# A change to a kernel

A Trainium2 kernel in raw Bass. Each change is traced through the code before it is run; then its result is given, and at the end why.

## The inputs

From the reference program:

~~~python
kernel_name = 'mk_recurrent_d2_jaxref_r8_a46f0c'
~~~

The reference program's inputs, by name, type and shape:

~~~text
L0_attn_hidden_states: float32 [8, 512, 256]
L0_attn_Wq: float32 [256, 2048]
L0_attn_Wk: float32 [256, 1024]
L0_attn_Wv: float32 [256, 1024]
L0_attn_Wg: float32 [256, 8]
L0_attn_Wc: float32 [2048, 256]
L0_attn_bc: float32 [256]
L0_ffn_Wr: float32 [32, 256]
L0_ffn_br: float32 [32]
L0_ffn_W1: float32 [32, 128, 256]
L0_ffn_W2: float32 [32, 256, 128]
L0_ffn_Ws1: float32 [256, 256]
L0_ffn_Ws2: float32 [256, 256]
L1_attn_Wu: float32 [256, 256]
L1_attn_bu: float32 [256]
L1_attn_Wv: float32 [256, 256]
L1_attn_bv: float32 [256]
L1_attn_Wg1: float32 [64, 256]
L1_attn_bg1: float32 [64]
L1_attn_Wg2: float32 [256, 64]
L1_attn_bg2: float32 [256]
L1_attn_conv_w: float32 [256, 1, 3]
L1_attn_conv_b: float32 [256]
L1_ffn_w_router: float32 [256, 16]
L1_ffn_we1: float32 [16, 256, 128]
L1_ffn_we3: float32 [16, 256, 128]
L1_ffn_we2: float32 [16, 128, 256]
L1_ffn_ws1: float32 [256, 512]
L1_ffn_ws3: float32 [256, 512]
L1_ffn_ws2: float32 [512, 256]
~~~

## The kernel

This version passes the check below. Parts that the changes do not touch are left out, as marked.

~~~python
from contextlib import ExitStack, contextmanager
import concourse.bass as bass
from concourse import mybir
F32 = mybir.dt.float32
F32R = mybir.dt.float32r
ALU = mybir.AluOpType
ACT = mybir.ActivationFunctionType
AX_X = mybir.AxisListType.X
P = 128
NB, T, D = 8, 512, 256
KC = D // P
TT = T // P
NT = NB * TT
HKV, REP, DH = 8, 2, 128
E0, TOP0, G0, TOPG0 = 32, 6, 8, 4
SHARED0 = 2
SCALE0 = 2.5
E1, TOP1 = 16, 4
SHARED1 = 4
# ... lines 20 to 34 left out
GROUP = 4
# ... lines 36 to 42 left out
        self.sem, self.per = sem, per
    def prime(self, engine, left=0):
        engine.sem_inc(self.sem, 2 * self.per - left)
    def __call__(self, i, k=None):
        return self.sem, i * self.per + (2 * self.per + (self.per if k is None else k))
class Space:
    def __init__(self, nc, ctx, tag):
        self.nc, self.ctx, self.tag, self.sems = nc, ctx, tag, []
    def sb(self, name, shape, dt=F32):
        return self.ctx.enter_context(self.nc.sbuf_tensor(f"{self.tag}_{name}", shape, dt))
    def ps(self, name, shape):
        return self.ctx.enter_context(self.nc.psum_tensor(f"{self.tag}_{name}", shape, F32))
    def sem(self, name):
        self.sems.append(self.ctx.enter_context(self.nc.semaphore(f"{self.tag}_{name}")))
        return self.sems[-1]
    @contextmanager
    def block(self):
        with self.nc.Block() as block:
            yield block
        for sem in self.sems:
            self.nc.gpsimd.sem_clear(sem)
    def steps(self, name, per):
        return Steps(self.sem(name), per)
# ... lines 66 to 69 left out
def constants(nc, c):
    with ExitStack() as ctx:
        s = Space(nc, ctx, "cst")
        filled, shaped = s.sem("filled"), s.sem("shaped")
        block = ctx.enter_context(s.block())
        @block.gpsimd
        def _(pool):
            pool.memset(c.mean[:, :], 1.0 / D)
            pool.memset(c.ones[:, :], 1.0)
            pool.memset(c.ones_r[:, :].bitcast(F32), 1.0)
            pool.memset(c.eps_ln[:, :], EPS_LN)
            pool.memset(c.eps_norm[:, :], EPS_NORM)
            pool.memset(c.ident[:, :], 0.0).then_inc(filled, 1)
            pool.memset(c.upto[:, :], 1.0).then_inc(filled, 1)
            pool.wait_ge(filled, 2)
            pool.affine_select(out=c.ident[:, :], in_=c.ident[:, :], compare_op=ALU.not_equal, fill=1.0,
                               base=0, pattern=[[-1, P]], channel_multiplier=1).then_inc(shaped, 1)
# ... lines 87 to 96 stand in the diff
        rstd = s.sb("rstd", [P, 2, T])
        newt = s.sb("newt", [P, T])
        lgt = s.sb("lgt", [P, 2, T])
        rw = s.sb("rw", [P, KC, P])
        rw_hi = s.sb("rw_hi", [P, KC, P], F32R)
        rw_lo = s.sb("rw_lo", [P, KC, P], F32R)
        mean_ps = s.ps("mean", [P, 2, T])
# ... lines 104 to 107 left out
        x_loaded = [s.steps(f"x_loaded{q}", 16) for q in range(2)]
        mean_ready = s.steps("mean_ready", 1)
        centred = s.steps("centred", KC)
# ... lines 111 to 115 left out
        normed = s.steps("normed", KC)
        hi_ready = s.steps("hi_ready", KC)
        lo_ready = s.steps("lo_ready", KC)
        log_ready = s.steps("log_ready", 1)
# ... lines 120 to 189 stand in the diff
                pe.wait_ge(*newton(i - 2))
                for k in range(KC):
                    mm = pe.matmul(var_ps[:, par], c.mean[:, :], sq[:, par, k], start=(k == 0), stop=(k == KC - 1))
                mm.then_inc(var_ready.sem, 1)
            def log_product(i, pair, par):
                pe.wait_ge(rw_split, 2)
                pe.wait_ge(*hi_ready(i))
                pe.wait_ge(*lo_ready(i))
                pe.wait_ge(*log_out(i - 2))
                for k in range(KC):
# ... lines 200 to 233 stand in the diff
                dve.tensor_tensor(newt[:, :], rstd[:, par], rstd[:, par], ALU.mult).then_inc(newton.sem, 1)
                dve.wait_ge(*newton(i, 1))
                dve.scalar_tensor_tensor(out=newt[:, :], in0=var_ps[:, par], scalar=EPS_LN, in1=newt[:, :],
                                         op0=ALU.add, op1=ALU.mult).then_inc(newton.sem, 1)
                dve.wait_ge(*newton(i, 2))
                dve.tensor_scalar(newt[:, :], newt[:, :], -0.5, 1.5, ALU.mult, ALU.add).then_inc(newton.sem, 1)
                dve.wait_ge(*newton(i, 3))
                dve.tensor_tensor(rstd[:, par], rstd[:, par], newt[:, :], ALU.mult).then_inc(newton.sem, 1)
# ... lines 242 to 244 left out
                for k in range(KC):
                    dve.tensor_tensor(xn[:, par, k], xc[:, par, k], rstd[:, par], ALU.mult).then_inc(normed.sem, 1)
            def take_logits(i, pair, par):
                dve.wait_ge(*tok_ready(i))
# ... lines 249 to 292 stand in the diff
            def copy_logits(i, pair, par):
# ... lines 294 to 318 stand in the diff
    def __call__(self, instruction):
        self.n += 1
        instruction.then_inc(self.sem, 1)
        self.engine.wait_ge(self.sem, self.n)
        return self.n
def decay_logs(nc, c, logits, g_rows):
    with ExitStack() as ctx:
        s = Space(nc, ctx, "dec")
# ... lines 327 to 329 left out
        before = s.sb("before", [P, NB, TT, HKV])
# ... lines 331 to 335 left out
        absz_ready, u_ready, log_ready, sums_ready, g_ready, turned, stored = (
            s.sem(n) for n in ("absz_ready", "u_ready", "log_ready", "sums_ready", "g_ready", "turned", "stored"))
        steps = s.sem("dve_steps")
        block = ctx.enter_context(s.block())
        @block.vector
        def _(dve):
# ... lines 342 to 344 left out
            dve.scalar_tensor_tensor(out=absz[:, :], in0=z[:, :], scalar=-1.0, in1=z[:, :],
                                     op0=ALU.mult, op1=ALU.max).then_inc(absz_ready, 1)
# ... lines 347 to 372 left out
        def _(act):
            act.preload_act_table_set("natural_log_exp_and_others")
            act.wait_ge(absz_ready, 1)
            act.activation(u[:, :], absz[:, :], ACT.Exp, scale=-1.0).then_inc(u_ready, 1)
        @block.tensor
        def _(pe):
            pe.wait_ge(log_ready, 1)
            pe.matmul(cum_ps[:, :, :, :].rearrange("p b j h -> p (b j h)"), c.upto[:, :], logg[:, :],
                      start=True, stop=True).then_inc(sums_ready, 1)
            pe.matmul(tot_ps[:, :, :, :].rearrange("p b j h -> p (b j h)"), c.ones[:, :], logg[:, :],
                      start=True, stop=True).then_inc(sums_ready, 1)
            pe.wait_ge(g_ready, 1)
            for half in range(2):
                mm = pe.transpose(turn_ps[:, half], g[:, :, :, :].rearrange("p b h j -> p (b h j)")[:, half * P:(half + 1) * P],
                                  c.ident[:, :])
            mm.then_inc(turned, 1)
        @block.sync
        def _(sp):
            sp.wait_ge(g_ready, 2)
            sp.dma_start(g_rows.rearrange("r (j t) -> (r j) t", t=P).rearrange("(a p) t -> p a t", p=P), g_t[:, :, :])\
              .then_inc(stored, 16)
            sp.wait_ge(stored, 16)
# ... lines 395 to 409 left out
def route0(nc, c, logits, bias_row, gates):
    with ExitStack() as ctx:
        s = Space(nc, ctx, "rt0")
        GS = E0 // G0
        bias = s.sb("bias", [P, E0])
        score = s.sb("score", [P, NT, E0])
        pair = s.sb("pair", [P, NT * G0, 6])
# ... lines 417 to 423 left out
        norm = s.sb("norm", [P, NT])
        g_t = s.sb("g_t", [P, NB, P])
        turn_ps = s.ps("turn", [P, NB, P])
        loaded, logit_ready, score_ready, gates_ready, turned, g_t_ready, stored = (
            s.sem(n) for n in ("loaded", "logit_ready", "score_ready", "gates_ready", "turned", "g_t_ready", "stored"))
        steps = s.sem("dve_steps")
        block = ctx.enter_context(s.block())
        @block.scalar
        def _(act):
            act.wait_ge(logit_ready, 1)
            act.activation(score[:, :, :], weight[:, :, :], ACT.Sigmoid).then_inc(score_ready, 1)
# ... lines 435 to 463 left out
        def _(pe):
            pe.wait_ge(gates_ready, 1)
            for b in range(NB):
                mm = pe.transpose(turn_ps[:, b], weight[:, b * TT:(b + 1) * TT].rearrange("p n e -> p (n e)"), c.ident[:, :])
            mm.then_inc(turned, 1)
        @block.sync
        def _(sp):
            sp.dma_start(bias[:, :], bias_row.to_broadcast([P, E0])).then_inc(loaded, 16)
            sp.dma_start(gates[E0:E0 + SHARED0, :].rearrange("e (n t) -> (e n) t", t=P), c.ones[0:SHARED0 * NT, :])\
              .then_inc(stored, 16)
            sp.wait_ge(g_t_ready, 1)
            store_gates(sp, gates, g_t, E0, TT, stored)
            sp.wait_ge(stored, 16 * (1 + TT))
def attention(nc, c, weights, g_rows):
    TILES = len(BANKS)
    with ExitStack() as ctx:
# ... lines 480 to 501 left out
        norm_ps = s.ps("norm", [P, T])
# ... lines 503 to 507 left out
        g_loaded = s.steps("g_loaded", 16)
# ... lines 509 to 523 left out
        summed = s.steps("summed", REP)
        logged = s.steps("logged", REP)
        inv_raw = s.steps("inv_raw", REP)
        fixed = s.steps("fixed", 3 * REP)
# ... lines 528 to 530 left out
        added = s.steps("added", KC)
        block = ctx.enter_context(s.block())
        def col(w, par, part, k=0):
# ... lines 534 to 539 left out
        def walk(engine, unit):
            with engine.Fori(0, HKV // 2) as pair:
                for par in range(2):
                    i0 = pair * (2 * NB) + par * NB
                    unit(i0, 0, par, pair, (i0 + 1, 1, par), (i0 - 1, NB - 1, 1 - par))
                    with engine.Fori(1, NB - 1) as b:
                        unit(i0 + b, b, par, pair, (i0 + b + 1, b + 1, par), (i0 + b - 1, b - 1, par))
                    unit(i0 + (NB - 1), NB - 1, par, pair, (i0 + NB, 0, 1 - par), (i0 + (NB - 2), NB - 2, par))
        LAST = HKV * NB - 1
# ... lines 549 to 555 left out
        def _(sp):
            w_loaded.prime(sp, left=-16 * (NB - 2))
            g_loaded.prime(sp)
            def load_w(h, b):
                sp.wait_ge(*w_ready(h, b - 1))
                sp.dma_start(w_raw[:, :], weights[h, :, bass.ds((b - 1) * W_SLICE, W_SLICE)]).then_inc(w_loaded.sem, 16)
            def load_g(i, b, h):
                sp.wait_ge(*decay_raw(i - 1))
                sp.dma_start(g_all[:, :], g_rows[bass.ds(b * HKV + h, 1), :].to_broadcast([P, T])).then_inc(g_loaded.sem, 16)
            sp.dma_start(a[:, :, :].rearrange("p q n -> p (q n)")[:, 0:W_USED], weights[0, :, 0:W_USED]).then_inc(w0_loaded, 16)
            load_g(0, 0, 0)
            def unit(i, b, par, pair, nxt, prev):
                if middle(b):
                    load_w(pair * 2 + (par + 1), b)
                load_g(nxt[0], nxt[1], next_head(pair, par, nxt))
            walk(sp, unit)
# ... lines 572 to 707 left out
            def invert(i, q):
                act.wait_ge(*logged(i, q + 1))
                act.activation(inv[:, :], inv[:, :], ACT.Exp, scale=-1.0).then_inc(inv_raw.sem, 1)
# ... lines 711 to 746 left out
        def _(dve):
# ... lines 748 to 789 left out
            def add(i, b, chunk):
# ... lines 791 to 795 left out
            def unit(i, b, par, pair, nxt, prev):
# ... lines 797 to 823 left out
        def _(pool):
# ... lines 825 to 835 left out
            def y_low(i):
                pool.wait_ge(*y_hi_ready(i, 1))
                pool.tensor_tensor(y_lo[:, 0], y[:, :], y_hi[:, 0].bitcast(F32), ALU.subtract).then_inc(y_ready.sem, 1)
# ... lines 839 to 845 left out
            def apply_decay(i, q):
                if q == 0:
                    pool.wait_ge(*decay_ready(i))
                for tile, (lo, hi) in enumerate(BANKS):
                    n = q * TILES + tile
                    pool.wait_ge(*squared(i, n + 1))
                    pool.tensor_tensor(a[:, q, lo:hi], a[:, q, lo:hi], decay[:, lo:hi], ALU.mult)\
                        .then_inc(decayed.sem, 1)
            pool.wait_ge(w0_hi_ready, 1)
            pool.tensor_tensor(w_lo[:, 0, 0:W_USED], a[:, :, :].rearrange("p q n -> p (q n)")[:, 0:W_USED], w_hi[:, 0, 0:W_USED].bitcast(F32),
                               ALU.subtract).then_inc(w_ready.sem, NB - 2)
            mask(0)
            apply_decay(0, 0)
            def unit(i, b, par, pair, nxt, prev):
                apply_decay(i, 1)
                mask(nxt[0])
                y_low(i)
                if middle(b):
# ... lines 864 to 870 stand in the diff
    W_G = W_SL * (NB - 2)
    ZB = 4
    AHEAD = ZB // NZ
    with ExitStack() as ctx:
        s = Space(nc, ctx, tag)
# ... lines 876 to 882 stand in the diff
        h_hi = s.sb("h_hi", [P, GROUP, T], F32R)
        h_lo = s.sb("h_lo", [P, GROUP, T], F32R)
        z_ps = s.ps("z", [P, ZB, T])
# ... lines 886 to 889 left out
        w0_loaded = [s.sem(f"w0_loaded{e}") for e in range(GROUP)]
# ... lines 891 to 894 left out
        g_loaded = [s.steps(f"g_loaded{q}", 16) for q in range(2)]
        projected = s.steps("projected", GROUP)
        silu_ready = s.steps("silu_ready", GROUP)
        act_ready = s.steps("act_ready", GROUP)
        h_ready = s.steps("h_ready", GROUP)
        h_hi_ready = s.steps("h_hi_ready", GROUP)
# ... lines 901 to 906 stand in the diff
                i0 = g * NB
                unit(i0, g, 0, 0, 0, par, size, (i0 + 1, g, 1, par, size))
                with engine.Fori(0, NB // 2 - 1) as pair:
                    for sub in (1, 0):
                        b = pair * 2 + (2 - sub)
                        unit(i0 + b, g, b, pair + (1 - sub), sub, par, size, (i0 + b + 1, g, b + 1, par, size))
                        if split and not last:
                            split(g + 1, 1 - par, pair * 2 + (1 - sub), i0 - 1)
                unit(i0 + (NB - 1), g, NB - 1, NB // 2 - 1, 1, par, size, None if last else (i0 + NB, g + 1, 0, 1 - par, GROUP))
            with engine.Fori(0, n_full // 2) as two:
                for par in range(2):
# ... lines 918 to 923 stand in the diff
            for q in g_loaded:
                q.prime(sp)
            def load_w(g, par, part, last):
                sp.wait_ge(*w_ready(g, part))
                sp.dma_start(w_raw[:, :], weights[g, :, bass.ds(part * W_SL, W_SL)]).then_inc(w_loaded.sem, 16)
            def unit(i, g, b, pr, sub, par, size, nxt):
# ... lines 930 to 942 stand in the diff
            used.prime(pe)
            def project(i, b, par, e, inc, inc_before):
                pe.wait_ge(*(h_ready(i, (e - AHEAD + 1) * inc) if e >= AHEAD
                             else h_ready(i - 1, (GROUP // inc_before + e - AHEAD + 1) * inc_before) if inc_before < GROUP // AHEAD
                             else h_ready(i - 1, (e + 1) * inc_before)))
                for n in range(NZ):
                    for k in range(KC):
                        at = e * W_E + (n * KC + k) * P
                        mm = product3(pe, z_ps[:, (e * NZ + n) % ZB], w_hi[:, par, at:at + P], w_lo[:, par, at:at + P],
                                      c.xn_hi[:, b, k], c.xn_lo[:, b, k], k == 0, k == KC - 1)
                mm.then_inc(projected.sem, inc)
            def unit(i, g, b, pr, sub, par, size, nxt):
                inc = GROUP // size
                if nxt and isinstance(nxt[2], int) and nxt[2] == 0:
                    pe.wait_ge(*w_ready(nxt[1]))
                pe.wait_ge(*added(i - 2))
                for e in range(GROUP):
                    if nxt and e < nxt[4]:
                        project(nxt[0], nxt[2], nxt[3], e, GROUP // nxt[4], inc)
                    if e < size:
                        pe.wait_ge(*h_split(i, (e + 1) * inc))
                        for chunk in range(KC):
                            at = e * W_E + NZ * KC * P + chunk * P
                            mm = product3(pe, out_ps[:, sub, chunk], w_hi[:, par, at:at + P], w_lo[:, par, at:at + P],
                                          h_hi[:, e], h_lo[:, e], e == 0, e == size - 1)
                        mm.then_inc(used.sem, inc)
            for e in range(GROUP):
                pe.wait_ge(w0_ready, e + 1)
                project(0, 0, 0, e, 1, 1)
            walk(pe, unit)
        @block.scalar
        def _(act):
# ... lines 975 to 982 stand in the diff
                act.activation(w_hi[:, par, bass.ds(part * W_SL, W_SL)], w_raw[:, :], ACT.Copy).then_inc(w_hi_ready.sem, 1)
            def silu(i, e, inc):
                act.wait_ge(*projected(i, (e + 1) * inc))
                act.wait_ge(*(h_ready(i, (e - 1) * inc) if e >= 2 else h_ready(i - 1)))
                act.activation(act_gate[:, e % 2], z_ps[:, e * NZ % ZB], ACT.Silu).then_inc(silu_ready.sem, inc)
            def unit(i, g, b, pr, sub, par, size, nxt):
                inc = GROUP // size
                for e in range(size + 1):
                    if swiglu and e < size:
                        silu(i, e, inc)
                    if e >= 1:
# ... lines 994 to 1003 stand in the diff
                counter.prime(dve)
            added.prime(dve, left=KC)
            for e in range(GROUP):
                dve.wait_ge(w0_hi_ready, e + 1)
                dve.tensor_tensor(w_lo[:, 0, e * W_E:(e + 1) * W_E], w_first[:, e],
                                  w_hi[:, 0, e * W_E:(e + 1) * W_E].bitcast(F32), ALU.subtract).then_inc(w0_ready, 1)
            dve.memset(out_ps[:, 1], 0.0).then_inc(cleared_ps, 1)
            dve.wait_ge(cleared_ps, 1)
            def low(i, e, inc):
                dve.wait_ge(*h_hi_ready(i, (e + 1) * inc))
                dve.tensor_tensor(h_lo[:, e], h[:, e % 2], h_hi[:, e].bitcast(F32), ALU.subtract).then_inc(h_split.sem, inc)
            def add(i, b, sub):
                dve.wait_ge(*used(i))
                for chunk in range(KC):
                    dve.tensor_tensor(c.acc[:, b, chunk], c.acc[:, b, chunk], out_ps[:, sub, chunk], ALU.add).then_inc(added.sem, 1)
            def unit(i, g, b, pr, sub, par, size, nxt):
                inc = GROUP // size
                if not swiglu:
                    dve.wait_ge(*g_loaded[sub](g * (NB // 2) + pr))
                for e in range(size):
                    n = (e + 1) * inc
                    z = z_ps[:, (e * NZ + NZ - 1) % ZB]
                    if swiglu:
                        dve.wait_ge(*act_ready(i, n))
                    else:
                        dve.wait_ge(*projected(i, n))
                        dve.wait_ge(*(h_ready(i, n - 2 * inc) if e >= 2 else h_ready(i - 1)))
                        dve.scalar_tensor_tensor(out=act_gate[:, e % 2], in0=z, scalar=0.0, in1=gate[:, sub, e],
                                                 op0=ALU.max, op1=ALU.mult).then_inc(act_ready.sem, inc)
                        dve.wait_ge(*act_ready(i, n))
                    dve.wait_ge(*(h_split(i, n - 2 * inc) if e >= 2 else h_split(i - 1)))
                    dve.tensor_tensor(h[:, e % 2], act_gate[:, e % 2], z, ALU.mult).then_inc(h_ready.sem, inc)
                    if e >= 1:
                        low(i, e - 1, inc)
                low(i, size - 1, inc)
                dve.wait_ge(cleared, 1 if isinstance(b, int) and b == 0 else len(acc_parts))
                if isinstance(b, int):
# ... lines 1041 to 1048 stand in the diff
            if swiglu:
                act_ready.prime(pool)
            def split_w(g, par, part, last):
                pool.wait_ge(*w_hi_ready(g, part + 1))
                cols = bass.ds(part * W_SL, W_SL)
# ... lines 1054 to 1071 stand in the diff
        s = Space(nc, ctx, "rt1")
        shifted = s.sb("shifted", [P, NT, E1])
        prob = s.sb("prob", [P, NT, E1 + 8])
        top8 = s.sb("top8", [P, NT, 8])
        pick = s.sb("pick", [P, NT, E1 + 8])
        weight = s.sb("weight", [P, NT, E1])
# ... lines 1078 to 1081 left out
        shifted_ready, exp_ready, shared_ready, gates_ready, turned, g_t_ready, stored = (
            s.sem(n) for n in ("shifted_ready", "exp_ready", "shared_ready", "gates_ready", "turned", "g_t_ready", "stored"))
        steps = s.sem("dve_steps")
        block = ctx.enter_context(s.block())
        @block.scalar
        def _(act):
            act.preload_act_table_set("natural_log_exp_and_others")
            act.wait_ge(shifted_ready, 1)
            act.activation(weight[:, :, :], shifted[:, :, :], ACT.Exp).then_inc(exp_ready, 1)
        @block.gpsimd
        def _(pool):
            pool.memset(shared[:, :], 1.0 / (TOP1 + 1)).then_inc(shared_ready, 1)
        @block.vector
        def _(dve):
# ... lines 1096 to 1100 left out
            dve.tensor_tensor(shifted[:, :, :], logits[:, :, :], by_tile(), ALU.subtract).then_inc(shifted_ready, 1)
# ... lines 1102 to 1114 left out
        def _(pe):
            pe.wait_ge(gates_ready, 1)
            for n in range(NT // TILES):
                mm = pe.transpose(turn_ps[:, n], weight[:, n * TILES:(n + 1) * TILES].rearrange("p n e -> p (n e)"), c.ident[:, :])
            mm.then_inc(turned, 1)
        @block.sync
        def _(sp):
            sp.wait_ge(shared_ready, 1)
            sp.dma_start(gates[E1:E1 + SHARED1, :].rearrange("e (n t) -> (e n) t", t=P), shared[0:SHARED1 * NT, :])\
              .then_inc(stored, 16)
            sp.wait_ge(g_t_ready, 1)
            store_gates(sp, gates, g_t, E1, TILES, stored)
            sp.wait_ge(stored, 16 * (1 + TILES))
def mix(nc, c, w_mix, cols):
    U, V, G1, G2 = 0, 1, 2, 3
    with ExitStack() as ctx:
# ... lines 1131 to 1139 left out
        gate = s.sb("gate", [P, KC, T])
# ... lines 1141 to 1163 left out
        summed = s.steps("summed", KC)
# ... lines 1165 to 1171 left out
        stored = s.steps("stored", KC)
        block = ctx.enter_context(s.block())
        def walk(engine, unit, end):
            unit(0, 0, None)
            with engine.Fori(0, NB // 2 - 1) as pair:
                for par in (1, 0):
                    i = pair * 2 + (2 - par)
                    unit(i, par, i - 1)
            unit(NB - 1, 1, NB - 2)
            end(NB - 1, 1)
# ... lines 1182 to 1187 left out
        def _(sp):
            sp.dma_start(w_raw[:, :], w_mix).then_inc(w_loaded, 16)
            sp.dma_start(col[:, :], cols).then_inc(col_loaded, 16)
        @block.tensor
        def _(pe):
# ... lines 1193 to 1200 left out
            def output(i):
                pe.wait_ge(*prod_split(i))
                pe.wait_ge(*stored(i - 1))
                for chunk in range(KC):
                    for k in range(KC):
                        at = w("u", k, chunk)
                        mm = product3(pe, out_ps[:, chunk], w_hi[:, at:at + P], w_lo[:, at:at + P],
                                      prod_hi[:, k], prod_lo[:, k], k == 0, k == KC - 1)
                    mm.then_inc(out_ready.sem, 1)
            def unit(i, par, prev):
# ... lines 1211 to 1214 left out
                for n, (name, out) in enumerate((("u", u_ps), ("v", v_ps))):
                    for chunk in range(KC):
                        mm = project(out[:, chunk], i, w(name, 0, chunk), KC * P)
# ... lines 1218 to 1228 left out
        def _(act):
# ... lines 1230 to 1240 left out
            def unit(i, par, prev):
# ... lines 1242 to 1261 left out
        def _(dve):
# ... lines 1263 to 1271 left out
            def unit(i, par, prev):
# ... lines 1273 to 1288 left out
                for k in range(KC):
                    dve.scalar_tensor_tensor(out=v[:, k], in0=v_ps[:, k], scalar=cc("bv", k), in1=gate[:, k],
                                             op0=ALU.add, op1=ALU.mult).then_inc(v_ready.sem, 1)
                for k in range(KC):
                    dve.wait_ge(*u_ready(i, k + 1))
                    dve.tensor_tensor_scan(total[:, k], ones[:, :], u[:, k], 0.0, ALU.mult, ALU.add).then_inc(summed.sem, 1)
# ... lines 1295 to 1298 left out
        def _(pool):
# ... lines 1300 to 1302 left out
            pool.tensor_tensor(w_lo[:, :], w_raw[:, :], w_hi[:, :].bitcast(F32), ALU.subtract).then_inc(w_ready, 1)
# ... lines 1304 to 1308 left out
            def unit(i, par, prev):
                pool.wait_ge(*hid_hi_ready(i))
                pool.tensor_tensor(hid_lo[:, :], hid[:, :], hid_hi[:, :].bitcast(F32), ALU.subtract).then_inc(hid_split.sem, 1)
                if prev is not None:
                    prod_low(prev)
                for k in range(KC):
                    pool.wait_ge(*conv_ready(i - 1))
                    pool.tensor_tensor(xn[:, k], c.xn_hi[:, i, k].bitcast(F32), c.xn_lo[:, i, k].bitcast(F32), ALU.add)\
                        .then_inc(xn_ready.sem, 1)
                for k in range(KC):
                    pool.wait_ge(*summed(i, k + 1))
                    pool.wait_ge(*v_ready(i, k + 1))
# ... lines 1321 to 1375 stand in the diff
        class c:
            mean = s.sb("mean", [P, P])
            ones = s.sb("ones", [P, P])
            ones_r = s.sb("ones_r", [P, P], F32R)
# ... lines 1380 to 1386 left out
            acc = s.sb("acc", [P, NB, KC, T])
        constants(nc, c)
        g_rows = nc.dram_tensor("g_rows", (NB * HKV, T), F32).ap()
        gates0 = nc.dram_tensor("gates0", (E0 + SHARED0, NB * T), F32).ap()
        with ExitStack() as c2:
            logits = Space(nc, c2, "l0").sb("logits", [P, NT, LOG0])
            layernorm(nc, c, "ln0", a["rw0"], LOG0, logits, a["x"])
            decay_logs(nc, c, logits, g_rows)
# ... lines 1395 to 1413 stand in the diff
def lay_out(v):
    import numpy as np
    f = {n: np.asarray(x) for n, x in v.items()}
    a = {"x": np.ascontiguousarray(f["L0_attn_hidden_states"].reshape(NB, T, KC, P).transpose(0, 3, 2, 1))}
# ... lines 1418 to 1436 left out
    a["w_e0"] = groups([inward(w1), w2], (E0 + SHARED0 + GROUP - 1) // GROUP)
# ... lines 1438 to 1441 left out
    a["w_e1"] = groups([inward(ins[0]), inward(ins[1]), w2], (E1 + SHARED1) // GROUP)
# ... lines 1443 to 1469 left out
~~~

## The check

Each version is built for the chip and then run in the instruction-level simulator with its race detector on. The run must end, and the outputs must be finite and agree with the reference within bounds. A version can fail by a data race, a semaphore race, a deadlock, NaN or inf, wrong values, a read of memory that it has not written, or a refusal by the build. The simulator fills memory that was never written with NaN and refuses most reads of bytes that still belong to an earlier tile.

## Change 1, to the kernel above

~~~diff
--- before.py
+++ after.py
@@ -87,10 +87,10 @@
             pool.affine_select(out=c.upto[:, :], in_=c.upto[:, :], compare_op=ALU.is_ge, fill=0.0,
                                base=0, pattern=[[1, P]], channel_multiplier=-1).then_inc(shaped, 1)
             pool.wait_ge(shaped, 2)
-def layernorm(nc, c, tag, rw_dram, n_log, logits, x_dram, combine=None):
+def layernorm(nc, c, tag, rw_dram, n_log, logits, x_dram=None):
     with ExitStack() as ctx:
         s = Space(nc, ctx, tag)
-        x = s.sb("x", [P, 2, KC, T])
+        x_buf = s.sb("x", [P, 2, KC, T]) if x_dram is not None else None
         xc = s.sb("xc", [P, 2, KC, T])
         sq = s.sb("sq", [P, 2, KC, T])
         xn = s.sb("xn", [P, 2, KC, T])
@@ -120,70 +120,50 @@
         log_out = s.steps("log_out", 1)
         tok_ready = s.steps("tok_ready", 1)
         tok_out = s.steps("tok_out", 1)
-        if combine:
-            mixer = s.sb("mixer", [P, 2, KC, T])
-            bias = s.sb("bias", [P, KC])
-            bias_loaded = s.sem("bias_loaded")
-            mixer_loaded = [s.steps(f"mixer_loaded{q}", 16) for q in range(2)]
-            silu_ready = s.steps("silu_ready", 1)
-            gated = s.steps("gated", KC)
-            x_ready = s.steps("x_ready", KC)
-            x_stored = [s.steps(f"x_stored{q}", 16) for q in range(2)]
         block = ctx.enter_context(s.block())
-        def x_there(i, pair, par):
-            return x_ready(i) if combine else x_loaded[par](pair)
-        def walk(engine, first, second=None, third=None, peel_last=False):
+        def x_row(i, par, k):
+            return c.acc[:, i, k] if x_dram is None else x_buf[:, par, k]
+        def walk(engine, *parts):
+            head = max(lag for lag, _ in parts)
+            head += head % 2
             def step(row):
-                first(*row(0))
-                if second:
-                    second(*row(1))
-                if third:
-                    third(*row(2))
-            first(0, 0, 0)
-            first(1, 0, 1)
-            if second:
-                second(0, 0, 0)
-            with engine.Fori(1, NB // 2 - (1 if peel_last else 0)) as pair:
+                for lag, part in parts:
+                    if row(lag):
+                        part(*row(lag))
+            def fixed(i):
+                step(lambda lag: (i - lag, (i - lag) // 2, (i - lag) % 2) if 0 <= i - lag < NB else None)
+            for i in range(head):
+                fixed(i)
+            with engine.Fori(head // 2, NB // 2) as pair:
                 for par in range(2):
-                    step(lambda d: (pair * 2 + (par - d), pair - (1 if d > par else 0), (par + d) % 2))
-            if peel_last:
-                for i in (NB - 2, NB - 1):
-                    step(lambda d: (i - d, (i - d) // 2, (i - d) % 2))
-            if second:
-                second(NB - 1, NB // 2 - 1, 1)
-            if third:
-                third(NB - 2, NB // 2 - 1, 0)
-                third(NB - 1, NB // 2 - 1, 1)
+                    step(lambda lag: (pair * 2 + (par - lag), pair + (par - lag) // 2, (par - lag) % 2))
+            for i in range(NB, NB + head):
+                fixed(i)
         @block.sync
         def _(sp):
             [q.prime(sp) for q in x_loaded]
-            if combine:
-                [q.prime(sp) for q in mixer_loaded]
             def load(i, pair, par):
-                if combine:
-                    sp.wait_ge(*gated(i - 2))
-                    sp.wait_ge(*x_ready(i - 2))
-                    sp.dma_start(mixer[:, par], combine.mixer[i]).then_inc(mixer_loaded[par].sem, 16)
-                    sp.wait_ge(*x_stored[par](pair - 1))
                 sp.wait_ge(*centred(i - 2))
-                sp.dma_start(x[:, par], x_dram[i]).then_inc(x_loaded[par].sem, 16)
-            if combine:
-                sp.dma_start(bias[:, :], combine.bias).then_inc(bias_loaded, 16)
+                sp.dma_start(x_buf[:, par], x_dram[i]).then_inc(x_loaded[par].sem, 16)
+            if x_dram is not None:
+                load(0, 0, 0)
+                load(1, 0, 1)
             sp.wait_ge(rw_cleared, 1)
             sp.dma_start(rw[:, :, 0:n_log], rw_dram).then_inc(rw_loaded, 16)
-            walk(sp, load)
-            if combine:
-                for q in x_stored:
-                    sp.wait_ge(*q(NB // 2 - 1))
+            if x_dram is not None:
+                with sp.Fori(1, NB // 2) as pair:
+                    for par in range(2):
+                        load(pair * 2 + par, pair, par)
         @block.tensor
         def _(pe):
             for counter in (mean_ready, var_ready, log_ready, tok_ready):
                 counter.prime(pe)
             def mean(i, pair, par):
-                pe.wait_ge(*x_there(i, pair, par))
+                if x_dram is not None:
+                    pe.wait_ge(*x_loaded[par](pair))
                 pe.wait_ge(*centred(i - 2))
                 for k in range(KC):
-                    mm = pe.matmul(mean_ps[:, par], c.mean[:, :], x[:, par, k], start=(k == 0), stop=(k == KC - 1))
+                    mm = pe.matmul(mean_ps[:, par], c.mean[:, :], x_row(i, par, k), start=(k == 0), stop=(k == KC - 1))
                 mm.then_inc(mean_ready.sem, 1)
             def variance(i, pair, par):
                 pe.wait_ge(*squared(i))
@@ -200,34 +180,27 @@
                     mm = product3(pe, log_ps[:, par], rw_hi[:, k], rw_lo[:, k], c.xn_hi[:, i, k], c.xn_lo[:, i, k],
                                   k == 0, k == KC - 1)
                 mm.then_inc(log_ready.sem, 1)
+            def turn_logits(i, pair, par):
                 pe.wait_ge(*log_out(i))
                 pe.wait_ge(*tok_out(i - 2))
                 for j in range(TT):
                     mm = pe.transpose(tok_ps[:, par, j * P:(j + 1) * P], lgt[:, par, j * P:(j + 1) * P], c.ident[:, :])
                 mm.then_inc(tok_ready.sem, 1)
-            walk(pe, mean, variance, log_product)
+            walk(pe, (0, mean), (4, turn_logits), (1, variance), (3, log_product))
         @block.vector
         def _(dve):
             for counter in (centred, newton, normed, tok_out):
                 counter.prime(dve)
             dve.wait_ge(rw_split, 1)
             dve.tensor_tensor(rw_lo[:, :, :], rw[:, :, :], rw_hi[:, :, :].bitcast(F32), ALU.subtract).then_inc(rw_split, 1)
-            if combine:
-                gated.prime(dve)
-                dve.wait_ge(bias_loaded, 16)
-            def gate(i, pair, par):
-                dve.wait_ge(*mixer_loaded[par](pair))
-                dve.wait_ge(*silu_ready(i))
-                for k in range(KC):
-                    dve.scalar_tensor_tensor(out=mixer[:, par, k], in0=mixer[:, par, k], scalar=bias[:, k:k + 1],
-                                             in1=c.acc[:, i, k], op0=ALU.add, op1=ALU.mult).then_inc(gated.sem, 1)
             def centre(i, pair, par):
-                dve.wait_ge(*x_there(i, pair, par))
+                if x_dram is not None:
+                    dve.wait_ge(*x_loaded[par](pair))
                 dve.wait_ge(*mean_ready(i))
                 dve.wait_ge(*squared(i - 2))
                 dve.wait_ge(*normed(i - 2))
                 for k in range(KC):
-                    dve.tensor_tensor(xc[:, par, k], x[:, par, k], mean_ps[:, par], ALU.subtract).then_inc(centred.sem, 1)
+                    dve.tensor_tensor(xc[:, par, k], x_row(i, par, k), mean_ps[:, par], ALU.subtract).then_inc(centred.sem, 1)
             def norm(i, pair, par):
                 dve.wait_ge(*rstd_raw(i))
                 dve.wait_ge(*newton(i - 1))
@@ -249,44 +222,26 @@
                 dve.tensor_copy(logits[:, bass.ds(i * TT, TT), :],
                                 tok_ps[:, par].rearrange("p (j n) -> p j n", j=TT)[:, :, 0:n_log])\
                    .then_inc(tok_out.sem, 1)
-            if not combine:
-                walk(dve, centre, norm, take_logits)
-            else:
-                gate(0, 0, 0)
-                def centre_and_gate(i, pair, par):
-                    last = isinstance(i, int) and i == NB - 1
-                    if not last:
-                        gate(i + 1, pair + par, 1 - par)
-                    centre(i, pair, par)
-                walk(dve, centre_and_gate, norm, take_logits, peel_last=True)
+            walk(dve, (0, centre), (2, norm), (4, take_logits))
         @block.scalar
         def _(act):
             for counter in (squared, ln_var, rstd_raw, hi_ready, log_out):
                 counter.prime(act)
-            if combine:
-                silu_ready.prime(act)
-                [q.prime(act) for q in x_stored]
-                act.preload_act_table_set("silu_and_others")
+            act.preload_act_table_set("natural_log_exp_and_others")
             act.wait_ge(rw_loaded, 16)
             act.activation(rw_hi[:, :, :], rw[:, :, :], ACT.Copy).then_inc(rw_split, 1)
-            if combine:
-                with act.Fori(0, NB) as i:
-                    act.activation(c.acc[:, i], c.acc[:, i], ACT.Silu).then_inc(silu_ready.sem, 1)
-            act.preload_act_table_set("natural_log_exp_and_others")
             def square(i, pair, par):
-                if combine:
-                    act.wait_ge(*x_ready(i))
-                    act.dma_start(combine.x_out[i], x[:, par]).then_inc(x_stored[par].sem, 16)
                 act.wait_ge(*var_ready(i - 2))
                 for k in range(KC):
                     act.wait_ge(*centred(i, k + 1))
                     act.activation(sq[:, par, k], xc[:, par, k], ACT.Square).then_inc(squared.sem, 1)
-            def high(i, pair, par):
+            def invert(i, pair, par):
                 act.wait_ge(*var_ready(i))
                 act.wait_ge(*normed(i - 2))
                 act.activation(rstd[:, par], var_ps[:, par], ACT.Ln, bias=c.eps_ln[:, :]).then_inc(ln_var.sem, 1)
                 act.wait_ge(*ln_var(i))
                 act.activation(rstd[:, par], rstd[:, par], ACT.Exp, scale=-0.5).then_inc(rstd_raw.sem, 1)
+            def high(i, pair, par):
                 for k in range(KC):
                     act.wait_ge(*normed(i, k + 1))
                     act.activation(c.xn_hi[:, i, k], xn[:, par, k], ACT.Copy).then_inc(hi_ready.sem, 1)
@@ -294,25 +249,17 @@
                 act.wait_ge(*log_ready(i))
                 act.wait_ge(*tok_ready(i - 2))
                 act.activation(lgt[:, par], log_ps[:, par], ACT.Copy).then_inc(log_out.sem, 1)
-            walk(act, square, high, copy_logits)
+            walk(act, (4, copy_logits), (3, high), (0, square), (1, invert))
         @block.gpsimd
         def _(pool):
             lo_ready.prime(pool)
             pool.memset(rw[:, :, :], 0.0).then_inc(rw_cleared, 1)
-            if combine:
-                x_ready.prime(pool)
-            def add_x(i, pair, par):
-                if combine:
-                    pool.wait_ge(*x_loaded[par](pair))
-                    for k in range(KC):
-                        pool.wait_ge(*gated(i, k + 1))
-                        pool.tensor_tensor(x[:, par, k], x[:, par, k], mixer[:, par, k], ALU.add).then_inc(x_ready.sem, 1)
             def low(i, pair, par):
                 for k in range(KC):
                     pool.wait_ge(*hi_ready(i, k + 1))
                     pool.tensor_tensor(c.xn_lo[:, i, k], xn[:, par, k], c.xn_hi[:, i, k].bitcast(F32), ALU.subtract)\
                         .then_inc(lo_ready.sem, 1)
-            walk(pool, add_x, low)
+            walk(pool, (3, low))
 class Chain:
     def __init__(self, engine, sem):
         self.engine, self.sem, self.n = engine, sem, 0
@@ -864,7 +811,7 @@
                     split_w(pair * 2 + (par + 1), 1 - par, b)
                 apply_decay(nxt[0], 0)
             walk(pool, unit)
-def experts(nc, c, tag, weights, gates, n_full, last_size, swiglu, mixer_out):
+def experts(nc, c, tag, weights, gates, n_full, last_size, swiglu, mixer, x_in, x_out, bias_in=None):
     NZ = 2 if swiglu else 1
     W_E = W_E1 if swiglu else W_E0
     W_SL = w_slice(W_E)
@@ -876,7 +823,11 @@
         w_hi = s.sb("w_hi", [P, 2, W_G], F32R)
         w_lo = s.sb("w_lo", [P, 2, W_G], F32R)
         w_raw = s.sb("w_raw", [P, W_SL])
-        w_first = s.sb("w_first", [P, GROUP, W_E])
+        shared_buf = s.sb("shared_buf", [P, 2, 2, KC * T])
+        w_first = shared_buf[:, :, :, :].rearrange("p q r n -> p (q r n)")[:, 0:GROUP * W_E].rearrange("p (e n) -> p e n", e=GROUP)
+        m_buf = [shared_buf[:, 0, q].rearrange("p (k t) -> p k t", k=KC) for q in range(2)]
+        x_buf = [shared_buf[:, 1, q].rearrange("p (k t) -> p k t", k=KC) for q in range(2)]
+        bias = s.sb("bias", [P, KC])
         gate = s.sb("gate", [P, 2, GROUP, T])
         act_gate = s.sb("act_gate", [P, 2, T])
         h = s.sb("h", [P, 2, T])
@@ -901,6 +852,14 @@
         h_split = s.steps("h_split", GROUP)
         used = s.steps("used", GROUP)
         added = s.steps("added", KC)
+        bias_loaded = s.sem("bias_loaded")
+        m_loaded = [s.steps(f"m_loaded{q}", 16) for q in range(2)]
+        x_loaded = [s.steps(f"x_loaded{q}", 16) for q in range(2)]
+        acc_silu = s.steps("acc_silu", 1)
+        biased = s.steps("biased", KC)
+        gated = s.steps("gated", 1)
+        x_ready = s.steps("x_ready", 1)
+        x_stored = [s.steps(f"x_stored{q}", 16) for q in range(2)]
         block = ctx.enter_context(s.block())
         def walk(engine, unit, split=None):
             def group(g, par, size, last):
@@ -918,6 +877,19 @@
                     group(two * 2 + par, par, GROUP, False)
             group(n_full, 0, last_size, True)
         LAST = n_full * NB + NB - 1
+        def in_last(g, b):
+            return isinstance(g, int) and g == n_full and not (isinstance(b, int) and b == 0)
+        def before(b, pr, sub):
+            return b - 1, pr if sub else pr - 1, 1 - sub
+        def finish_row(engine, r, pair, par):
+            engine.wait_ge(*acc_silu(r))
+            engine.wait_ge(*m_loaded[par](pair))
+            if bias_in is not None:
+                engine.wait_ge(*biased(r))
+            engine.tensor_tensor(m_buf[par], m_buf[par], c.acc[:, r], ALU.mult).then_inc(gated.sem, 1)
+            engine.wait_ge(*gated(r))
+            engine.wait_ge(*x_loaded[par](pair))
+            engine.tensor_tensor(c.acc[:, r], x_buf[par], m_buf[par], ALU.add).then_inc(x_ready.sem, 1)
         @block.sync
         def _(sp):
             w_loaded.prime(sp, left=-16 * (NB - 2))
@@ -930,13 +902,21 @@
                 sp.wait_ge(*act_ready(i - 2))
                 src = gates[bass.ds(g * GROUP, size), bass.ds(b * T, T)]
                 sp.dma_start(gate[:, sub, 0:size], src.unsqueeze(0).to_broadcast([P, size, T])).then_inc(g_loaded[sub].sem, 16)
+                if isinstance(g, int) and g == n_full:
+                    sp.wait_ge(*x_ready(b - 2))
+                    sp.dma_start(m_buf[sub], mixer[b]).then_inc(m_loaded[sub].sem, 16)
+                    sp.dma_start(x_buf[sub], x_in[b]).then_inc(x_loaded[sub].sem, 16)
             for e in range(GROUP):
                 sp.dma_start(w_first[:, e], weights[0, :, e * W_E:(e + 1) * W_E]).then_inc(w0_loaded[e], 16)
+            if bias_in is not None:
+                sp.dma_start(bias[:, :], bias_in).then_inc(bias_loaded, 16)
+            for q in m_loaded + x_loaded:
+                q.prime(sp)
             for (b0, b1), stored in zip(acc_parts, mixer_stored):
-                sp.dma_start(mixer_out[b0:b1].rearrange("b p k t -> p b k t"), c.acc[:, b0:b1]).then_inc(stored, 16)
-            walk(sp, unit, load_w)
+                sp.dma_start(mixer[b0:b1].rearrange("b p k t -> p b k t"), c.acc[:, b0:b1]).then_inc(stored, 16)
             for stored in mixer_stored:
                 sp.wait_ge(stored, 16)
+            walk(sp, unit, load_w)
         @block.tensor
         def _(pe):
             projected.prime(pe)
@@ -975,8 +955,9 @@
             w_hi_ready.prime(act, left=2 - NB)
             silu_ready.prime(act)
             h_hi_ready.prime(act)
-            if swiglu:
-                act.preload_act_table_set("silu_and_others")
+            acc_silu.prime(act)
+            biased.prime(act)
+            act.preload_act_table_set("silu_and_others")
             def split_w(g, par, part, last):
                 act.wait_ge(*w_loaded(g, 16 * (part + 1)))
                 act.wait_ge(*used(last))
@@ -994,10 +975,23 @@
                         act.wait_ge(*h_ready(i, e * inc))
                         act.wait_ge(*used(i - 1, e * inc))
                         act.activation(h_hi[:, e - 1], h[:, (e - 1) % 2], ACT.Copy).then_inc(h_hi_ready.sem, inc)
+                if in_last(g, b):
+                    silu_row(i - 1, *before(b, pr, sub))
+            def silu_row(i, r, pair, par):
+                if bias_in is not None:
+                    act.wait_ge(*m_loaded[par](pair))
+                    for k in range(KC):
+                        act.activation(m_buf[par][:, k], m_buf[par][:, k], ACT.Identity, bias=bias[:, k:k + 1])\
+                           .then_inc(biased.sem, 1)
+                act.wait_ge(*added(i))
+                act.activation(c.acc[:, r], c.acc[:, r], ACT.Silu).then_inc(acc_silu.sem, 1)
+            if bias_in is not None:
+                act.wait_ge(bias_loaded, 16)
             for e in range(GROUP):
                 act.wait_ge(w0_loaded[e], 16)
                 act.activation(w_hi[:, 0, e * W_E:(e + 1) * W_E], w_first[:, e], ACT.Copy).then_inc(w0_hi_ready, 1)
             walk(act, unit, split_w)
+            silu_row(LAST, NB - 1, NB // 2 - 1, 1)
         @block.vector
         def _(dve):
             for counter in (h_ready, h_split) + (() if swiglu else (act_ready,)):
@@ -1041,8 +1035,15 @@
                     add(i - 1, (b - 1) % NB, 1 - sub)
                 else:
                     add(i - 1, b - 1, 1 - sub)
+                if swiglu and in_last(g, b):
+                    finish_row(dve, *before(b, pr, sub))
+            if swiglu:
+                gated.prime(dve)
+                x_ready.prime(dve)
             walk(dve, unit)
             add(LAST, NB - 1, 1)
+            if swiglu:
+                finish_row(dve, NB - 1, NB // 2 - 1, 1)
         @block.gpsimd
         def _(pool):
             w_ready.prime(pool, left=2 - NB)
@@ -1054,18 +1055,33 @@
                 pool.tensor_tensor(w_lo[:, par, cols], w_raw[:, :], w_hi[:, par, cols].bitcast(F32), ALU.subtract)\
                     .then_inc(w_ready.sem, 1)
             def unit(i, g, b, pr, sub, par, size, nxt):
+                inc = GROUP // size
+                if swiglu:
+                    pool.wait_ge(*g_loaded[sub](g * (NB // 2) + pr))
+                    for e in range(size):
+                        pool.wait_ge(*silu_ready(i, (e + 1) * inc))
+                        pool.tensor_tensor(act_gate[:, e % 2], act_gate[:, e % 2], gate[:, sub, e], ALU.mult)\
+                            .then_inc(act_ready.sem, inc)
+                if in_last(g, b):
+                    store_row(*before(b, pr, sub))
+            def store_row(r, pair, par):
                 if not swiglu:
-                    return
-                inc = GROUP // size
-                pool.wait_ge(*g_loaded[sub](g * (NB // 2) + pr))
-                for e in range(size):
-                    pool.wait_ge(*silu_ready(i, (e + 1) * inc))
-                    pool.tensor_tensor(act_gate[:, e % 2], act_gate[:, e % 2], gate[:, sub, e], ALU.mult)\
-                        .then_inc(act_ready.sem, inc)
+                    finish_row(pool, r, pair, par)
+                pool.wait_ge(*x_ready(r))
+                pool.wait_ge(*x_stored[par](pair - 1))
+                pool.dma_start(x_out[r], c.acc[:, r]).then_inc(x_stored[par].sem, 16)
             for (b0, b1), stored in zip(acc_parts, mixer_stored):
                 pool.wait_ge(stored, 16)
                 pool.memset(c.acc[:, b0:b1], 0.0).then_inc(cleared, 1)
+            for q in x_stored:
+                q.prime(pool)
+            if not swiglu:
+                gated.prime(pool)
+                x_ready.prime(pool)
             walk(pool, unit, split_w)
+            store_row(NB - 1, NB // 2 - 1, 1)
+            for q in x_stored:
+                pool.wait_ge(*q(NB // 2 - 1))
 def route1(nc, c, logits, gates):
     TILES = P // E1
     with ExitStack() as ctx:
@@ -1321,55 +1337,6 @@
                     pool.wait_ge(*prod_split(i - 1))
                     pool.tensor_tensor(prod[:, k], total[:, k], v[:, k], ALU.mult).then_inc(prod_ready.sem, 1)
             walk(pool, unit, lambda i, par: prod_low(i))
-def finish(nc, c, x1, mixer, out):
-    with ExitStack() as ctx:
-        s = Space(nc, ctx, "fin")
-        x = s.sb("x", [P, 2, KC, T])
-        m = s.sb("m", [P, 2, KC, T])
-        act_ffn = s.sb("act_ffn", [P, 2, KC, T])
-        x_loaded = [s.steps(f"x_loaded{q}", 16) for q in range(2)]
-        m_loaded = [s.steps(f"m_loaded{q}", 16) for q in range(2)]
-        stored = [s.steps(f"stored{q}", 16) for q in range(2)]
-        silu_ready = s.steps("silu_ready", 1)
-        gated = s.steps("gated", 1)
-        summed = s.steps("summed", 1)
-        block = ctx.enter_context(s.block())
-        def rows(engine):
-            with engine.Fori(0, NB // 2) as pair:
-                for par in range(2):
-                    yield pair, par, pair * 2 + par
-        @block.sync
-        def _(sp):
-            for q in x_loaded + m_loaded:
-                q.prime(sp)
-            for pair, par, i in rows(sp):
-                sp.wait_ge(*stored[par](pair - 1))
-                sp.dma_start(x[:, par], x1[i]).then_inc(x_loaded[par].sem, 16)
-                sp.dma_start(m[:, par], mixer[i]).then_inc(m_loaded[par].sem, 16)
-        @block.scalar
-        def _(act):
-            silu_ready.prime(act)
-            for q in stored:
-                q.prime(act)
-            act.preload_act_table_set("silu_and_others")
-            for pair, par, i in rows(act):
-                act.wait_ge(*gated(i - 2))
-                act.activation(act_ffn[:, par], c.acc[:, i], ACT.Silu).then_inc(silu_ready.sem, 1)
-                act.wait_ge(*summed(i))
-                act.dma_start(out[i], x[:, par]).then_inc(stored[par].sem, 16)
-            for q in stored:
-                act.wait_ge(*q(NB // 2 - 1))
-        @block.vector
-        def _(dve):
-            gated.prime(dve)
-            summed.prime(dve)
-            for pair, par, i in rows(dve):
-                dve.wait_ge(*silu_ready(i))
-                dve.wait_ge(*m_loaded[par](pair))
-                dve.tensor_tensor(act_ffn[:, par], act_ffn[:, par], m[:, par], ALU.mult).then_inc(gated.sem, 1)
-                dve.wait_ge(*gated(i))
-                dve.wait_ge(*x_loaded[par](pair))
-                dve.tensor_tensor(x[:, par], x[:, par], act_ffn[:, par], ALU.add).then_inc(summed.sem, 1)
 def program(nc, a, out):
     with ExitStack() as ctx:
         s = Space(nc, ctx, "all")
@@ -1395,19 +1362,16 @@
             route0(nc, c, logits, a["br0"], gates0)
         attention(nc, c, a["w_att"], g_rows)
         mixer0 = nc.dram_tensor("mixer0", (NB, P, KC, T), F32).ap()
-        experts(nc, c, "moe0", a["w_e0"], gates0, E0 // GROUP, SHARED0, False, mixer0)
         x1 = nc.dram_tensor("x1", (NB, P, KC, T), F32).ap()
+        experts(nc, c, "moe0", a["w_e0"], gates0, E0 // GROUP, SHARED0, False, mixer0, a["x"], x1, a["bc0"])
         mixer1 = nc.dram_tensor("mixer1", (NB, P, KC, T), F32).ap()
         gates1 = nc.dram_tensor("gates1", (E1 + SHARED1, NB * T), F32).ap()
-        class combine:
-            mixer, bias, x_out = mixer0, a["bc0"], x1
         with ExitStack() as c2:
             logits = Space(nc, c2, "l1").sb("logits", [P, NT, E1])
-            layernorm(nc, c, "ln1", a["rw1"], E1, logits, a["x"], combine)
+            layernorm(nc, c, "ln1", a["rw1"], E1, logits)
             route1(nc, c, logits, gates1)
         mix(nc, c, a["w_mix"], a["cols"])
-        experts(nc, c, "moe1", a["w_e1"], gates1, (E1 + SHARED1 - 1) // GROUP, GROUP, True, mixer1)
-        finish(nc, c, x1, mixer1, out)
+        experts(nc, c, "moe1", a["w_e1"], gates1, (E1 + SHARED1 - 1) // GROUP, GROUP, True, mixer1, x1, out)
 def by_chunk(w):
     import numpy as np
     return np.ascontiguousarray(w.reshape(KC, P, -1).transpose(1, 0, 2))
~~~

### Trace

1. Hunks in order.
   - `layernorm` signature: `combine` goes; `x` becomes `x_buf`, present only with `x_dram`.
   - `walk` becomes a list of (lag, part), and `x_row` picks `c.acc` or `x_buf`.
   - The `combine` buffers and semaphores, and the sync loads and waits tied to them, are removed.
   - PE: `turn_logits` is split from `log_product`, with lags 0, 4, 1, 3.
   - DVE: gating goes, with lags 0, 2, 4.
   - ACT: `invert` is split from `high`, with order 4, 3, 0, 1.
   - Pool: `add_x` goes, and `low` is at lag 3.
   - `experts`: `w_first` becomes a view of `shared_buf`, shared with `m_buf` and `x_buf`. There are new semaphores, `finish_row`, `silu_row`, `store_row` and sync loads in the last group.
   - `finish` is deleted and `program` rewired.

2. Counter arithmetic. `__call__` gives `i * per + 2 * per + (per or k)`, and `prime` adds `2 * per - left`. For `normed` with per = KC = 2, the prime is 4. normed(-2) = 2, normed(-1) = 4, normed(0) = 6.

3. `walk` indices. For DVE, head = max(0, 2, 4) = 4. fixed(0..3) run, then `Fori(2, 4)` gives steps 4 to 7, then fixed(8..11). Lag 4 sees rows 0 to 7, and lag 2 sees step 2 as row 0 and step 9 as row 7. Inside the loop, with par 0 and lag 1, the row is (2·pair − 1, pair − 1, 1), which is right. For the pool, lag 3 gives head 4: row 0 at step 3, rows 1 to 4 in the loop, rows 5 to 7 after it. Every row is visited once, so coverage closes.

4. PE across engines at step s.
   - `mean(s)` waits for `centred(s - 2)`, done by DVE at step s−2.
   - `turn_logits(s-4)` waits for `log_out(s-4)`, which ACT does first in its step s from PE's `log_product` of step s−1.
   - `variance(s-1)` waits for `squared(s-1)` from ACT step s−1, and for `newton(s-3)` from DVE step s−1.
   - `log_product(s-3)` waits for `hi_ready(s-3)`, which ACT issues at step s before `square(s)`, and for `lo_ready(s-3)` from the pool.
   None of these forms a cycle, provided DVE finishes each of its steps.

5. ACT at step s. `copy_logits(s-4)` needs PE step s−1. `high(s-3)` needs `normed(s-3)`, which is DVE step s−1. `square(s)` needs `centred(s)`, the first part of DVE step s. `invert(s-1)` needs `var_ready(s-1)`, which PE gives after `turn_logits(s-4)`, and `normed(s-3)`. No cycle here either, again on the same condition.

6. Does DVE finish its steps? The parts are `walk(dve, (0, centre), (2, norm), (4, take_logits))`, and `step` goes through them in that order. `centre(i)` has, ahead of its subtractions, the waits `dve.wait_ge(*mean_ready(i))`, `dve.wait_ge(*squared(i - 2))` and `dve.wait_ge(*normed(i - 2))`.
   - Step 0: `centre(0)` asks normed(-2) = 2. The prime gave 4, so it passes. norm(-2) is skipped.
   - Step 1: `centre(1)` asks normed(-1) = 4 and passes. norm(-1) is skipped.
   - Step 2: `centre(2)` asks normed(0) = 6. The counter stands at 4.

7. Who could raise `normed` from 4 to 6? The only printed increments are in the norm part: `dve.tensor_tensor(xn[:, par, k], xc[:, par, k], rstd[:, par], ALU.mult).then_inc(normed.sem, 1)`. It first runs for row 0 at step 2, behind `centre(2)` in DVE's own stream. The wait in `centre(2)` stands ahead of it in that stream, and the engine's instruction stream is one in-order queue, so nothing from `norm(0)` can issue. DVE waits on itself.

8. Was this order sound before? The old walk ran `first(*row(0))`, then `second(*row(1))`. Norm of row 0 ran in the prologue, after `first(1, 0, 1)` and ahead of the first loop trip's `centre(2)`. The new lag of 2 places norm(i−2) after centre(i), while the wait on `normed(i - 2)` is kept. The other engines then drain: ACT's `square(2)` waits for `centred(2, 1)`, and PE's later parts wait for ACT. Nothing releases DVE.

9. Could something fail sooner in `ln0`? `load(0)` and `load(1)` write separate halves of `x_buf`, and the later ones wait on `centred(i - 2)`. The DVE split of `rw` waits for ACT's `rw_split`. `mean(0)` and `mean(1)` wait on `x_loaded`. `square(0)` waits on `centred(0, k+1)`. `invert(0)` waits on `var_ready(0)`, and `ln_var` orders Ln before Exp. No unordered access appears before step 2.

10. Could the build refuse `experts` for space? Per partition in moe1, taking `W_SL` as 4·768/6 = 512: `w_hi` and `w_lo` 49152, `w_raw` 2048, `shared_buf` 16384, `gate` 16384, `act_gate` and `h` 8192, `h_hi` and `h_lo` 16384, bias 8. That is 108552 bytes. The constants and `acc`, with `xn_hi` and `xn_lo` at 32768 each, come to 98304 + 5·512 + 8 = 100872, if the left-out lines 1380 to 1386 hold no further large tensor. The sum 209424 is below about 208 KiB by about 3,400 bytes. It fits on the printed lines, with one unseen declaration possible. `w_first` needs 3072 of the 4096 elements in `shared_buf`.

11. `experts` tail, briefly. `x_ready(b - 2)` asks b + 1 against a prime of 2, and row b−2 is finished in unit b−1, so sync does not starve. `mixer` is reread only after `mixer_stored` is awaited. `m_buf` overwrites `w_first` only after `act_ready(i - 2)` in the last group, long after both readers. `silu_row` waits for `added` of its row, and `store_row` waits for `x_ready(r)`. These orderings hold, though `experts` is reached only after `ln0`.

12. Weighing. The self-wait in DVE at `centre(2)` is certain on every schedule and comes in the first layernorm. The only rival that could precede it is a build refusal through tight SBUF, and the printed sum fits. The forecast is a hang: DVE waits for normed ≥ 6 with 4 in the counter, and the instructions that would supply the rest are queued behind that wait.

Verdict before the run: it deadlocks (chance of passing: 3 in 100).

### Result

The version deadlocked.

~~~text
DeadlockException: Deadlock detected!
simulate(): machine quiescent with 11 timeline(s) still parked — deadlock:
  Core 0: DVE waits for an instruction of its own.
  The program has branches, so an instruction said to be still to come may never run.
  Core 0: DVE is stuck at I-374 (TensorTensor, kernel.py:203): ln0_normed (Sem114) is 4 and must be >= 6. DVE I-388 (TensorTensor, kernel.py:219) would add 1, but comes 8 instructions after this wait, on the same engine; 11 more instructions would add to it.
  Core 0: PL is stuck at I-759 (TensorTensor, kernel.py:260): ln0_hi_ready (Sem115) is 4 and must be >= 5. ACT I-609 (Activation, kernel.py:247) would add 1, but comes 5 instructions after I-600, where ACT is stuck; 11 more instructions would add to it.
  Core 0: PE is stuck at I-156 (EventSemaphore, just before kernel.py:172): ln0_squared (Sem109) is 8 and must be >= 10. ACT I-600 (Activation, kernel.py:237) would add 1, but ACT is stuck at it; 7 more instructions would add to it.
  Core 0: ACT is stuck at 
~~~

## Trying a fix

Steps 6 and 7 found it: the message's DVE line shows `ln0_normed` at 4 where `centre(2)` needs 6, with I-388 later on DVE. The other stuck engines follow. With `norm` kept at lag 2 and the wait protecting `xc` kept as well, `norm` must precede `centre`.

~~~diff
--- before.py
+++ after.py
@@ -223,5 +223,5 @@
                                 tok_ps[:, par].rearrange("p (j n) -> p j n", j=TT)[:, :, 0:n_log])\
                    .then_inc(tok_out.sem, 1)
-            walk(dve, (0, centre), (2, norm), (4, take_logits))
+            walk(dve, (2, norm), (0, centre), (4, take_logits))
         @block.scalar
         def _(act):
~~~

At step s, `norm(s - 2)` needs `invert(s - 2)` from ACT step s-1, which needs only `centred(s - 1)` and PE work of step s-1. Then `centre(s)` finds its count. Lags, coverage and space stay the same, and both layernorms use this walk. The left-out waits inside `norm` likely concern row i-2 of `xn` and are met at step s-1. The remaining risk is a second fault in the rewritten tail of `experts`, which the deadlock kept from running. Chance of passing: 86 in 100.

The patched version stopped with an error in the simulator.

~~~text
RuntimeError: Attempt to update semaphore #202 moe0_x_stored0 in software dma but it must start at 0 and instead its value is 32
~~~

### A second try, on top of the first

The first deadlock is gone: the run reached `moe0`, where a fault it had hidden shows. The message says semaphore 202, `moe0_x_stored0`, must start at 0 for a software DMA but is 32. `prime` on `steps("x_stored0", 16)` adds 2 * 16 = 32, and `store_row` then issues `pool.dma_start(x_out[r], c.acc[:, r])` with its increment on that semaphore. The Trainium skill's DMA page says a DMA from GpSimd is SWDGE, and that a DMA semaphore must be 0 at first use. The change set this off by moving the stores from ACT to Pool while keeping the prime. A repair must separate the two. ACT is chosen because the old `finish` ran primed stores there. `x_stored1` has the same slip and moves too; no other Pool DMA is printed.

~~~diff
--- before.py
+++ after.py
@@ -958,4 +958,6 @@
             acc_silu.prime(act)
             biased.prime(act)
+            for q in x_stored:
+                q.prime(act)
             act.preload_act_table_set("silu_and_others")
             def split_w(g, par, part, last):
@@ -986,4 +988,7 @@
                 act.wait_ge(*added(i))
                 act.activation(c.acc[:, r], c.acc[:, r], ACT.Silu).then_inc(acc_silu.sem, 1)
+                act.wait_ge(*x_ready(r))
+                act.wait_ge(*x_stored[par](pair - 1))
+                act.dma_start(x_out[r], c.acc[:, r]).then_inc(x_stored[par].sem, 16)
             if bias_in is not None:
                 act.wait_ge(bias_loaded, 16)
@@ -993,4 +998,6 @@
             walk(act, unit, split_w)
             silu_row(LAST, NB - 1, NB // 2 - 1, 1)
+            for q in x_stored:
+                act.wait_ge(*q(NB // 2 - 1))
         @block.vector
         def _(dve):
@@ -1068,12 +1075,7 @@
                 if not swiglu:
                     finish_row(pool, r, pair, par)
-                pool.wait_ge(*x_ready(r))
-                pool.wait_ge(*x_stored[par](pair - 1))
-                pool.dma_start(x_out[r], c.acc[:, r]).then_inc(x_stored[par].sem, 16)
             for (b0, b1), stored in zip(acc_parts, mixer_stored):
                 pool.wait_ge(stored, 16)
                 pool.memset(c.acc[:, b0:b1], 0.0).then_inc(cleared, 1)
-            for q in x_stored:
-                q.prime(pool)
             if not swiglu:
                 gated.prime(pool)
@@ -1081,6 +1083,4 @@
             walk(pool, unit, split_w)
             store_row(NB - 1, NB // 2 - 1, 1)
-            for q in x_stored:
-                pool.wait_ge(*q(NB // 2 - 1))
 def route1(nc, c, logits, gates):
     TILES = P // E1
~~~

The stores become HWDGE DMAs from ACT, primed as in the old `finish`. The new risk is ACT waiting on `x_ready(r)`: `finish_row` needs `acc_silu(r)`, which ACT gives just before, and the loads of row r from one unit earlier. ACT has by then done its part of unit i, so DVE or Pool can reach `finish_row` and no cycle forms. Each semaphore counts four stores, ending at 96, as the final wait asks. A fault later in `ln1` or `moe1` could still show. Chance of passing: 82 in 100.

The patched version passed the check.

The run confirms both patches together: the deadlock and the refusal over `moe0_x_stored0` are gone, in the simulator only, since the patched version was not run on a chip. The second patch cures its fault, though no run tested each hunk alone. It gives up Pool's issue of the stores, and ACT now waits for `x_ready(r)` before its next unit. Unprimed Pool stores waiting for `pair * 16` are another place to mend, not run. The first try said that `invert(s - 2)` needs only `centred(s - 1)` and PE work of step s-1. It also waits for `normed(s - 4)`, which DVE gives at step s-2, so the new order still holds. That try also rested on waits inside `norm` that are left out of the print; only the runs bear it out there.

## Why change 1 failed

A wait cannot be met by an increment that follows it in its own engine's stream. That rule comes from the code and the message. The skill page on DVE calls its queue one in-order queue, so a chip would hang too (not run). Before the change, the old walk issued `second(0, 0, 0)` before the loop's first `first`.

The runs showed a second rule: a semaphore that a software DMA updates must start at 0, so it cannot also carry a prime. It comes from the simulator's message. Before the change, ACT issued both sets of primed stores, `combine.x_out[i]` in `layernorm` and `out[i]` in `finish`. Those are hardware-generated DMAs, and the check accepted the primes on them.

The trace in hindsight. The forecast of the first failure was right. Steps 6 and 7 decided it, and step 8 rightly names what protected the same wait before.

The terms listed in step 10 recount to 108552, 100872 and 209424 bytes, and the 3072 elements of `w_first` fit in 4096. Step 10 rested on the left-out lines 1380 to 1386 and on an assumed `W_SL`. The run reached the simulator, which settles that the build did not refuse the failing version.

Step 11 looked at the waits of the `experts` tail and not at which engine issues the stores on the primed `x_stored`. The first failing run never reached that code, and the first try showed the fault in it. The patched version passed with the stores moved to ACT, so it bears out the orderings kept from the change, but not the Pool stores as first written.

To carry over. When a software-pipelined walk gets new lags or a new order of parts, take each wait on a counter that the same engine raises, and check at the first trip beyond the prime that the part raising it is issued before the part waiting. When a DMA moves to Pool, check also that its semaphore is still 0 at the first DMA, with no prime on it.
